# Transformer with two attention layers, squared-ReLU feed-forward and decision trees

A Trainium2 kernel in raw Bass, and a series of changes to it. Each change is traced through the code, then its result is given.

The kernel takes 16 sequences as `PAIRS` = 8 pairs and runs eight phases on each pair: attention in phases 0, 1, 4 and 5, a squared-ReLU feed-forward in 2 and 3, decision trees in 6 and 7. Each engine has its own program, and semaphores whose counts grow with the pair, phase and step order the engines. The tensor engine works in eight PSUM banks: in attention `bank[0]` and `bank[1]` take the score maxima, `bank[2]` to `bank[5]` the scores, `bank[6]` the weighted values, and `bank[6]` and `bank[7]`, at times with `bank[0]` and `bank[1]`, the transposes and projections. Operands are split into high and low fp16 parts, and `PRODUCTS` sums three of the four products. Work for the next phase or pair is interleaved with the current one, so a bank is reused as soon as a count shows that its reader is done.

## The inputs

The reference program's inputs, by name, type and shape:

~~~text
L0_attn_hidden_states: float32 [16, 512, 256]
L0_attn_w_q: float32 [256, 256]
L0_attn_w_k: float32 [256, 256]
L0_attn_w_v: float32 [256, 256]
L0_attn_w_o: float32 [256, 256]
L0_ffn_fast_b: float32 [16, 16]
L0_ffn_w_fc: float32 [1024, 256]
L0_ffn_w_proj: float32 [256, 1024]
L0_ffn_u: float32 [1024, 16]
L0_ffn_v: float32 [16, 256]
L0_ffn_gate: float32 []
L1_attn_qkv_w: float32 [768, 256]
L1_attn_qkv_b: float32 [768]
L1_attn_out_w: float32 [256, 256]
L1_attn_out_b: float32 [256]
L1_ffn_W_in: float32 [2040, 256]
L1_ffn_b_in: float32 [2040]
L1_ffn_W_out: float32 [256, 2040]
~~~

## The kernel

This version passes the check below. Parts that the changes do not touch are left out, as marked.

~~~python
import concourse.bass as bass
from concourse import mybir
from contextlib import ExitStack
import numpy as np
F32 = mybir.dt.float32
F16 = mybir.dt.float16
ACT = mybir.ActivationFunctionType
ALU = mybir.AluOpType
AX = mybir.AxisListType
P = 128
B, S, D = 16, 512, 256
T = S // P
KD = D // P
H = 16
HD = D // H
HH = P // HD
G = 4
NG = H // G
QSCALE = HD ** -0.5
BLK = 256
F0 = 1024
M0 = F0 // P
PAR, DEPTH = 8, 7
NODES = 2 ** (DEPTH + 1) - 1
INNER = 2 ** DEPTH - 1
LEAVES = NODES - INNER
EPS = 1e-5
RANK = 16
HI, LO = 0, 1
QPART = [HI, HI, LO]
KPART = [HI, LO, HI]
SLOTS = len(QPART)
WS = 64.0
HALF = 64
MROW = SLOTS * HD
NMR = 3 * (S // BLK)
KROWS = MROW + NMR
PAIR = 2
PAIRS = B // PAIR
PHASES = 8
ATT = {0: 0, 1: 1, 4: 2, 5: 3}
NATT = len(ATT)
UNITS = PAIR * M0
TREES = PAIR * PAR
LEAD = 7
ROWS = G * NMR
def build(nc, t, out):
    ctx = ExitStack()
    with ctx:
        def sb(name, shape, dt=F32):
            return ctx.enter_context(nc.sbuf_tensor(name, shape, dt))
        def sem(name):
            return ctx.enter_context(nc.semaphore(name))
# ... lines 54 to 108 left out
        def halves(q):
            return x[q][:].rearrange("p (a b) d -> p a (b d)", a=2)
        def flat(lo, hi):
            return pr[:, lo:hi, :].rearrange("p a s -> p (a s)")
# ... lines 113 to 120 left out
        ps = ctx.enter_context(nc.psum_tensor("ps", [P, 8, S], F32))
# ... lines 122 to 186 left out
        loads = [
            (raw_fc, t["wfcT"].rearrange("(k p) n -> p k n", p=P)),
            (raw_pr, t["wprT"].rearrange("(k p) n -> p k n", p=P)),
            (fbs, t["fast_b"]), (uTs, t["uT"]), (vs, t["v"]), (gate[:], t["gate"]),
            (idf[:], t["idf"]), (idb[:], t["idb"].bitcast(F16)),
            *((raw_attn[:, i], w.rearrange("(k p) n -> p k n", p=P)) for i, w in enumerate(
                (t["wq0"], t["wk0"], t["wv0"], t["wo0"], t["wqkvT"][:, 0:D], t["wqkvT"][:, D:2 * D], t["wqkvT"][:, 2 * D:3 * D], t["wo1T"]))),
# ... lines 194 to 200 left out
        ALL_IN = 16 * (len(loads) - PAIR)
        w_parts = [(raw_attn[:, 4 * l + i], w[l][:, HI], w[l][:, LO]) for l in range(2) for i, w in enumerate((wq, wk, wv, wo))]
        w_parts += [
            (raw_in, *(win[:, p].rearrange("p k a n -> p k (a n)") for p in (HI, LO))),
            (raw_out[0:INNER, :, 0, :], wout[0:INNER, HI, :, 0, :], wout[0:INNER, LO, :, 0, :]),
            (raw_out[0:LEAVES, :, 1, :], wout[0:LEAVES, HI, :, 1, :], wout[0:LEAVES, LO, :, 1, :]),
            (raw_fc, wfc[:, HI], wfc[:, LO]),
        ]
        TERN = 18
        NORM = {0: 0, 1: 1, 2: 2, 4: 3, 3: 4, 5: 5, 6: 6, 7: 7}
        DONE = {0: 0, 2: 1, 1: 2, 3: 3, 4: 4, 5: 5, 6: 6, 7: 7}
        T_BANK = {0: (7, 6), 1: (6, 7), 2: (1, 7), 3: (6, 7), 4: (0, 1), 5: (6, 7), 6: (1, 7), 7: (7, 6)}
        Q_BANK = {0: (6, 7, 6, 7), 1: (7, 7, 7, 7), 4: (0, 1, 6, 7), 5: (7, 7, 7, 7)}
        V_BANK = {0: (6, 7), 1: (7, 7), 4: (0, 1), 5: (7, 7)}
        N_BANK = {0: (7, 7, 7, 7), 1: (7, 0, 1, 7), 4: (7, 7, 7, 7), 5: (7, 6, 7, 6)}
        A_BANK = {0: (7, 0), 1: (0, 1), 4: (7, 0), 5: (7, 6)}
        P_BANK = {0: (1, 0), 1: (7, 6), 4: (1, 0), 5: (7, 6)}
        FFN = {2: 0, 3: 1, 6: 2, 7: 3}
        NFFN = len(FFN)
        def group_at(ph, g):
            return NG if ph % 2 and g == 0 else g
        def nat_h(ph):
            return h2 if ph == 1 else h[:]
        row_bank = bank[7].bitcast(F16)[0:ROWS]
        def sel_at(a, leaf):
            return bank[leaf if a < TREES - 4 else 6 + leaf]
        @block.sync
        def _(sp):
            for dst, src in loads[:-PAIR]:
                sp.dma_start(dst, src).then_inc(w_in, 16)
            for q in range(PAIR):
                sp.dma_start(*loads[len(loads) - PAIR + q]).then_inc(y_out[q], 16)
            def load(q, wrap):
                sp.dma_start(x[q][:], t["x"][bass.ds(wrap * PAIR + q, 1)].rearrange("o (t p) d -> p (o t) d", p=P)).then_inc(x_in[q], 16)
            load(0, 0)
            load(1, 0)
            sp.wait_ge(w_lo, len(w_parts))
            for half in range(2):
                sp.dma_start(kst[half * HALF + MROW:half * HALF + KROWS].rearrange("p q a s -> p (q a) s"),
                             t["krows"].bitcast(F16).rearrange("r (a s) -> r a s", a=H)).then_inc(krows_in, 16)
            def stack_up(n, ai, c):
                hf, (dst, slots) = c // 2, ((qst, QPART), (kst, KPART))[c % 2]
                for part in (HI, LO):
                    sp.wait_ge((qk_hi, qk_lo)[part], n * 4 + (c + 1))
                    for s in range(SLOTS):
                        if slots[s] == part:
                            for half in range(2):
                                sp.dma_start(dst[half * HALF + s * HD:half * HALF + (s + 1) * HD, ai % 2, hf * G:(hf + 1) * G, :],
                                             parts[half * HALF:(half + 1) * HALF, part, c, :]).then_inc(stack[hf], 16)
            def rows_up(n, ai, g):
                sp.wait_ge(mrow_sb, n * NG + (g + 1))
                for half in range(2):
                    sp.dma_start(qst[half * HALF + MROW:half * HALF + KROWS, ai % 2, 2 * g:2 * g + 2, :],
                                 nrow[half * (ROWS // 2):(half + 1) * (ROWS // 2), g % 2, :]).then_inc(mstack[g % 2], 16)
            def send(b, q):
                sp.wait_ge(x_upd, (b * PHASES + 6 + q) * 2 + 2)
                sp.dma_start(out[bass.ds(b * PAIR + q, 1)].rearrange("o (t p) d -> p (o t) d", p=P),
                             xs[q].rearrange("p a (b d) -> p (a b) d", b=2)).then_inc(y_out[q], 16)
            def replace(b, q):
                sp.wait_ge(ln_h, b * (PHASES * T) + (7 + q) * T)
                sp.dma_start(xs[q], halves(q)).then_inc(x_kept[q], 16)
                sp.wait_ge(x_kept[q], b * 16 + 16)
                if b + 1 < PAIRS:
                    load(q, b + 1)
            for c in range(4):
                stack_up(0, 0, c)
            rows_up(0, 0, 0)
            for b in range(PAIRS):
                more = b + 1 < PAIRS
                for ai in range(NATT):
                    n = b * NATT + ai
                    if ai % 2 == 0:
                        rows_up(n, ai, 1)
                        stack_up(n + 1, ai + 1, 0)
                        stack_up(n + 1, ai + 1, 1)
                        rows_up(n, ai, 2)
                        rows_up(n, ai, 3)
                        stack_up(n + 1, ai + 1, 2)
                        stack_up(n + 1, ai + 1, 3)
                        rows_up(n + 1, ai + 1, 0)
                    else:
                        for g in range(1, NG):
                            rows_up(n, ai, g)
                    if ai == 1:
                        for c in range(4):
# ... lines 286 to 307 left out
        def _(pool):
# ... lines 309 to 312 left out
            def rstd_of(b, ph):
                pool.wait_ge(ln_mv, (b * PHASES + NORM[ph]) * 7 + 7)
                nc.gpsimd.tensor_tensor(rstd[:], vpe[:], mhalf[:], ALU.pow).then_inc(ln_rstd, 1)
            def qk_low(n, c):
                pool.wait_ge(qk_sb, n * 4 + (c + 1))
                nc.gpsimd.tensor_tensor(parts[:, LO, c, :], qk[:, c % 2, :], parts[:, HI, c, :], ALU.subtract).then_inc(qk_lo, 1)
            def split_maxima(n, l, g):
                u, k = g % 2, n * (4 * NG) + 4 * g
                pool.wait_ge(max_rd, n * (H * T) + (g + 1) * (G * T))
                a = nmax[:, u] if l == 0 else nmax[:, u, :, 0:1, :].to_broadcast([P, T * 2, 2, 2])
                nc.gpsimd.tensor_tensor(np_[:, u, :, 0], a, zero[:].to_broadcast([P, T * 2, 2, 2]), ALU.add).then_inc(msplit, 1)
                pool.wait_ge(msplit, k + 1)
# ... lines 325 to 333 left out
            def square(b, c):
                pool.wait_ge(relu_rd, b * UNITS + (c + 1))
                nc.gpsimd.tensor_tensor(r2[:, c % 4, :], rr[:, c % 4, :], rr[:, c % 4, :], ALU.mult).then_inc(sq, 1)
            def square_low(b, c):
                pool.wait_ge(sq_hi, b * UNITS + (c + 1))
                nc.gpsimd.tensor_tensor(rlo[:, c % M0, :], r2[:, c % 4, :], rhi[:, c % M0, :], ALU.subtract).then_inc(sq_lo, 1)
# ... lines 340 to 343 left out
            def attention_even(b, ph):
                n, l = b * NATT + ATT[ph], ph // 4
                if l:
                    rstd_of(b, 5)
                split_maxima(n, l, 1)
                qk_low(n + 1, 0)
                split_maxima(n, l, 2)
                qk_low(n + 1, 1)
                split_maxima(n, l, 3)
                if l:
                    add_bias(b, 0)
                qk_low(n + 1, 2)
                split_maxima(n + 1, l, 0)
                qk_low(n + 1, 3)
            def attention_odd(b, ph):
                n, l = b * NATT + ATT[ph], ph // 4
                split_maxima(n, l, 1)
                split_maxima(n, l, 2)
                split_maxima(n, l, 3)
                if l:
                    add_bias(b, 1)
                rstd_of(b, ph + 1)
# ... lines 366 to 418 left out
        def _(act):
# ... lines 420 to 429 left out
            def hT_high(b, ph, k):
                act.wait_ge(hT_ps, (b * PHASES + NORM[ph]) * KD + (k + 1))
                nc.scalar.activation(hT[ph % 2][:, HI, k, :], bank[T_BANK[ph][k]], ACT.Copy).then_inc(hT_hi, 1)
            def qk_read(n, ph, c):
                l = ph // 4
# ... lines 435 to 437 left out
                src = bank[Q_BANK[ph][c]]
                nc.scalar.activation(parts[:, HI, c, :], src, ACT.Identity, scale=scale, bias=bias).then_inc(qk_hi, 1)
                if c >= 2:
                    act.wait_ge(qk_lo, n * 4 + (c - 1))
# ... lines 442 to 451 left out
            def out_read(n, ph, g):
                act.wait_ge(pv_step, n * H + (g + 1) * T)
                nc.scalar.activation(oT[:, group_at(ph, g), :], bank[6], ACT.Copy).then_inc(oT_sb, 1)
            def attn_high(n, ph, k):
                act.wait_ge(aT_ps, n * KD + (k + 1))
                nc.scalar.activation(hT[ph % 2][:, HI, k, :], bank[A_BANK[ph][k]], ACT.Copy).then_inc(aT_hi, 1)
            def exps(b, ph, s, hf):
                n, g = b * NATT + ATT[ph], s // G
# ... lines 460 to 465 left out
            def attention_even(b, ph):
                n, nxt = b * NATT + ATT[ph], ph + 1
                for s in range(H):
                    exps(b, ph, s, 0)
                    if s % G == 3 and s > 3:
                        out_read(n, ph, s // G - 1)
                    exps(b, ph, s, 1)
                    if s % G == 1:
                        row_read(*((n, (s + 3) // G) if s < 13 else (n + 1, 0)))
                    if s in (1, 2):
                        hT_high(b, nxt, s - 1)
                    if s in (3, 4):
                        qk_read(n + 1, nxt, s - 3)
                    if s in (7, 8) and nxt < 4:
                        values(n + 1, nxt, s - 7)
                    if s in (11, 12):
                        qk_read(n + 1, nxt, s - 9)
            def attention_odd(b, ph):
                n, nxt = b * NATT + ATT[ph], ph + 1
                for s in range(H):
                    exps(b, ph, s, 0)
                    if s == 3:
                        out_read(n - 1, ph - 1, NG - 1)
                    if s % G == 3 and s > 3:
                        out_read(n, ph, s // G - 1)
                    exps(b, ph, s, 1)
                    if s % G == 1 and s < 13:
                        row_read(n, (s + 3) // G)
                    if s in (8, 9):
                        attn_high(n - 1, ph - 1, s - 8)
                    if s == 14:
                        hT_high(b, nxt, 0)
                        hT_high(b, nxt, 1)
# ... lines 499 to 503 left out
            def square_high(b, c):
                act.wait_ge(sq, b * UNITS + (c + 1))
                nc.scalar.activation(rhi[:, c % M0, :], r2[:, c % 4, :], ACT.Copy).then_inc(sq_hi, 1)
# ... lines 507 to 588 left out
        def _(dve):
# ... lines 590 to 634 left out
            def stats_of(q, tt):
                nc.vector.bn_stats(stats[:, tt, :], x[q][:, tt, :]).then_inc(ln_stats, 1)
# ... lines 637 to 658 left out
            def hT_low(b, ph, k):
                dve.wait_ge(hT_hi, (b * PHASES + NORM[ph]) * KD + (k + 1))
                nc.vector.tensor_tensor(hT[ph % 2][:, LO, k, :], bank[T_BANK[ph][k]], hT[ph % 2][:, HI, k, :], ALU.subtract).then_inc(hT_lo, 1)
            def values(n, ph, j):
                dve.wait_ge(v_ps, n * 2 + (j + 1))
# ... lines 664 to 667 left out
            def maxima(n, l, e, tts):
                u, half, slot = e // G % 2, e % 2, e % G // 2
                for tt in tts:
                    dve.wait_ge(max_ps, n * (H * T) + (T * e + tt + 1))
                    if l == 0:
                        nc.vector.tensor_reduce(nmax[:, u, 2 * tt + half, :, slot], bank[tt % 2].rearrange("p (a s) -> p a s", s=BLK),
                                                AX.X, ALU.max, negate=True).then_inc(max_rd, 1)
                    else:
                        nc.vector.tensor_reduce(nmax[:, u, 2 * tt + half, 0, slot:slot + 1], bank[tt % 2],
                                                AX.X, ALU.max, negate=True).then_inc(max_rd, 1)
            def natural(n, ph, tt):
                nat = bank[N_BANK[ph][tt]].rearrange("p (a c) -> p a c", c=2 * HD)
                dve.wait_ge(nat_ps, n * T + (tt + 1))
                nc.vector.reciprocal(rden[:, tt, :], nat[:, :, HD]).then_inc(rden_sb, 1)
                dve.wait_ge(rden_sb, n * T + (tt + 1))
                nc.vector.tensor_tensor(nat_h(ph)[:, tt, :].rearrange("p (a d) -> p a d", d=HD), nat[:, :, 0:HD],
                                        rden[:, tt, :].rearrange("p (a o) -> p a o", o=1).to_broadcast([P, H, HD]),
                                        ALU.mult).then_inc(attn_sb, 1)
            def attn_low(n, ph, k):
                dve.wait_ge(aT_hi, n * KD + (k + 1))
                nc.vector.tensor_tensor(hT[ph % 2][:, LO, k, :], bank[A_BANK[ph][k]], hT[ph % 2][:, HI, k, :], ALU.subtract).then_inc(aT_lo, 1)
            def attn_residual(b, ph, half):
                q = ph % 2
# ... lines 691 to 713 left out
            def attention_even(b, ph):
                n, l, nxt = b * NATT + ATT[ph], ph // 4, ph + 1
                for s in range(H):
                    ahead = (n, l, s + LEAD) if s + LEAD < H else (n + 1, l, s + LEAD - H)
                    maxima(*ahead, (0, 1))
                    if s == 0 and l:
                        stats_after(b, 3, 0)
                        stats_after(b, 3, 1)
                    if s == 1 and l:
                        normalise(b, 5)
                    if s in (2, 3):
                        hT_low(b, nxt, s - 2)
                    if s in (8, 9) and l:
                        values(n + 1, nxt, s - 8)
                    maxima(*ahead, (2, 3))
                    if s == 0 and l:
                        moments(b, 5)
            def attention_odd(b, ph):
                n, l, nxt = b * NATT + ATT[ph], ph // 4, ph + 1
                for s in range(H):
                    if s + LEAD < H:
                        maxima(n, l, s + LEAD, (0, 1))
                    if s in (4, 5):
                        natural(n - 1, ph - 1, s - 4)
                    if s in (7, 8):
                        natural(n - 1, ph - 1, s - 5)
                    if s in (9, 10):
                        attn_low(n - 1, ph - 1, s - 9)
                    if s in (11, 12):
                        attn_residual(b, ph - 1, s - 11)
                        stats_after(b, ph - 1, s - 11)
                    if s == 12:
                        moments(b, nxt)
                        normalise(b, nxt)
                    if s == 15:
                        hT_low(b, nxt, 0)
                        hT_low(b, nxt, 1)
                    if s + LEAD < H:
                        maxima(n, l, s + LEAD, (2, 3))
# ... lines 753 to 762 left out
            for b in range(PAIRS):
# ... lines 764 to 802 left out
                n3, n4 = b * NATT + 3, (b + 1) * NATT
                def lead_tiles(i):
                    e, tt = lead[i]
                    maxima(n4, 0, e, (tt, tt + 1))
# ... lines 807 to 866 left out
        def _(pe):
# ... lines 868 to 871 left out
            for j in range(2):
                for k in range(KD):
                    i = mm(bank[j], onesf, wabs[:, k * F0 + j * S:k * F0 + (j + 1) * S], start=k == 0, stop=k == KD - 1)
                i.then_inc(mean_ps, 1)
            pe.wait_ge(abs_done, 2)
            for k in range(M0):
                i = mm(bank[2][:, 0:D], onesp, wabs[:, k * D:(k + 1) * D], start=k == 0, stop=k == M0 - 1)
            i.then_inc(mean_ps, 1)
            for j in range(2):
                mm(bank[4 + j][0:RANK], fbs, uTs[:, j * S:(j + 1) * S], start=True, stop=True).then_inc(g1_ps, 1)
            pe.wait_ge(g1_sb, 1)
            pe.wait_ge(tern, 1)
            for k in range(KD):
                for j in range(2):
                    mm(bank[[0, 6][k] + j], vs[:, k * P:(k + 1) * P], g1[:, j * S:(j + 1) * S],
                       start=True, stop=True).then_inc(low_ps, 1)
            pe.wait_ge(w_lo, len(w_parts))
            pe.wait_ge(krows_in, 32)
            PRODUCTS = ((HI, HI), (LO, HI), (HI, LO))
            def by_weight(out_ps, w, col, width, src, arrive=None):
                for k in range(KD):
                    if arrive:
                        arrive(k)
                    for i, (a, c) in enumerate(PRODUCTS):
                        ins = mm(out_ps, w[:, a, k, col:col + width], src[:, c, k, :], start=k + i == 0, stop=k == KD - 1 and i == 2)
                return ins
            def by_token(out_ps, w, tt, src):
                for k in range(KD):
                    for i, (a, c) in enumerate(PRODUCTS):
                        ins = mm(out_ps, src[:, c, k, tt * P:(tt + 1) * P], w[:, a, k, :], start=k + i == 0, stop=k == KD - 1 and i == 2)
                return ins
            def transposed(b, ph, k):
                m = b * PHASES + NORM[ph]
                pe.wait_ge(ln_h, m * T + T)
                for tt in range(T):
                    i = nc.tensor.transpose(bank[T_BANK[ph][k]][:, tt * P:(tt + 1) * P], h[:, tt, k * P:(k + 1) * P], idf[:])
                i.then_inc(hT_ps, 1)
            def hT_read(b, ph, k):
                pe.wait_ge(hT_hi, (b * PHASES + NORM[ph]) * KD + (k + 1))
                pe.wait_ge(hT_lo, (b * PHASES + NORM[ph]) * KD + (k + 1))
            def qk_unit(n, ph, c, part=None):
                l, out_ps = ph // 4, bank[Q_BANK[ph][c]]
                for k in range(KD):
                    if part in (None, k):
                        for i, (a, d) in enumerate(PRODUCTS):
                            ins = mm(out_ps, (wq, wk)[c % 2][l][:, a, k, c // 2 * P:c // 2 * P + P], hT[ph % 2][:, d, k, :],
                                     start=k + i == 0, stop=k == KD - 1 and i == 2)
                if part in (None, KD - 1):
                    ins.then_inc(qk_ps, 1)
            def v_unit(n, ph, j, part=None):
                l = ph // 4
                for i in range(2):
                    if part in (None, i):
                        ins = by_token(bank[V_BANK[ph][j]][:, i * D:(i + 1) * D], wv[l], 2 * j + i, hT[ph % 2])
                if part in (None, 1):
                    ins.then_inc(v_ps, 1)
            def maxima(n, ai, e, tt, first=True):
                v = T * e + tt
                if first and e % (2 * G) == 0 and tt == 0:
# ... lines 931 to 933 left out
                lo, hi = e % 2 * HALF, e % 2 * HALF + MROW
                mm(bank[tt % 2], qst[lo:hi, ai % 2, e // 2, tt * P:(tt + 1) * P], kst[lo:hi, ai % 2, e // 2, :],
                   start=True, stop=True).then_inc(max_ps, 1)
            def maxima_rows(n, g):
                pe.wait_ge(msplit, n * (4 * NG) + 4 * (g + 1))
                for tt in range(T):
                    i = nc.tensor.transpose(row_bank[:, tt * P:(tt + 1) * P], npart[:, g % 2, tt, :], idb[:])
                i.then_inc(mrow_ps, 1)
            def scores(n, ai, s, kt):
                lo, hi = s % 2 * HALF, s % 2 * HALF + KROWS
                i = mm(bank[2 + kt], kst[lo:hi, ai % 2, s // 2, kt * P:(kt + 1) * P], qst[lo:hi, ai % 2, s // 2, :], start=True, stop=True)
                if kt % 2:
                    i.then_inc(exp_ps, 1)
            def weighted(n, ai, g, kt):
                if kt == 0 and not (ai == 0 and g == 0):
                    pe.wait_ge(oT_sb, n * NG + g)
                if kt == 0 and g == 0:
                    pe.wait_ge(v_sb, n * 2 + 2)
                pe.wait_ge(exp_rd, n * (2 * H) + (2 * (G * g + G - 1) + kt // 2 + 1))
                for j in range(G):
                    i = mm(bank[6][32 * j:32 * j + 32], vn[:, ai % 2, kt, G * g + j, :], probs[:, g % 2, kt, j, :],
                           start=kt == 0, stop=kt == T - 1)
                i.then_inc(pv_step, 1)
            def natural(n, ph, tt):
                for g in range(NG):
                    i = nc.tensor.transpose(bank[N_BANK[ph][tt]][:, g * P:(g + 1) * P], oT[:, group_at(ph, g), tt * P:(tt + 1) * P], idf[:])
                i.then_inc(nat_ps, 1)
            def attn_T(n, ph, k):
                for tt in range(T):
                    i = nc.tensor.transpose(bank[A_BANK[ph][k]][:, tt * P:(tt + 1) * P], nat_h(ph)[:, tt, k * P:(k + 1) * P], idf[:])
                i.then_inc(aT_ps, 1)
            def projected(n, ph, half):
                for i in range(2):
                    ins = by_token(bank[P_BANK[ph][half]][:, i * D:(i + 1) * D], wo[ph // 4], 2 * half + i, hT[ph % 2])
                ins.then_inc(proj_ps, 1)
            def pair_of_tiles(b, ph, n, ahead, s, hf):
                for kt in (2 * hf, 2 * hf + 1):
                    if ahead:
                        maxima(*ahead, kt)
                    if kt % 2 == 0:
                        if s == 0:
                            if ph % 2:
                                pe.wait_ge(exp_rd, n * (2 * H) + (hf - 1))
                            if ph == 4 and hf:
                                pe.wait_ge(scl_mul, b * (2 * PAIR) + 2 * PAIR)
                        else:
                            pe.wait_ge(exp_rd, n * (2 * H) + (2 * s + hf - 1))
                    scores(n, ATT[ph], s, kt)
            def attention_even(b, ph):
                ai, nxt = ATT[ph], ph + 1
                n = b * NATT + ai
                for s in range(H):
                    ahead = (n, ai, s + LEAD) if s + LEAD < H else (n + 1, ai + 1, s + LEAD - H)
                    if s % G == 0:
                        g = s // G
                        pe.wait_ge(mstack[g % 2], n * (2 * 32) + 32 * (g // 2 + 1))
                    pair_of_tiles(b, ph, n, ahead, s, 0)
                    if s >= G:
                        weighted(n, ai, s // G - 1, s % G)
                    pair_of_tiles(b, ph, n, ahead, s, 1)
                    if s == 1:
                        maxima_rows(n, 1)
                        transposed(b, nxt, 0)
                    if s == 2:
                        pe.wait_ge(mrow_sb, n * NG + 2)
                        transposed(b, nxt, 1)
                    if s == 3:
                        hT_read(b, nxt, 0)
                        hT_read(b, nxt, 1)
                        qk_unit(n + 1, nxt, 0)
                    if s == 4:
                        pe.wait_ge(qk_sb, (n + 1) * 4 + 1)
                        qk_unit(n + 1, nxt, 1)
                    if s == 5:
                        pe.wait_ge(qk_sb, (n + 1) * 4 + 2)
                        maxima_rows(n, 2)
                    if s == 6:
                        pe.wait_ge(mrow_sb, n * NG + 3)
                        v_unit(n + 1, nxt, 0, 0)
                    if s == 7:
                        v_unit(n + 1, nxt, 0, 1)
                    if s == 8:
                        pe.wait_ge(v_sb, (n + 1) * 2 + 1)
                        v_unit(n + 1, nxt, 1)
                    if s == 9:
                        pe.wait_ge(v_sb, (n + 1) * 2 + 2)
                        maxima_rows(n, 3)
                    if s == 10:
                        pe.wait_ge(mrow_sb, n * NG + 4)
                        qk_unit(n + 1, nxt, 2, 0)
                    if s == 11:
                        qk_unit(n + 1, nxt, 2, 1)
                    if s == 12:
                        pe.wait_ge(qk_sb, (n + 1) * 4 + 3)
                        qk_unit(n + 1, nxt, 3)
                    if s == 13:
                        pe.wait_ge(qk_sb, (n + 1) * 4 + 4)
                        maxima_rows(n + 1, 0)
            def attention_odd(b, ph):
                ai, nxt = ATT[ph], ph + 1
                n = b * NATT + ai
                for s in range(H):
                    ahead = (n, ai, s + LEAD) if s + LEAD < H else None
                    if s % G == 0:
                        g = s // G
                        pe.wait_ge(mstack[g % 2], n * (2 * 32) + 32 * (g // 2 + 1))
                    pair_of_tiles(b, ph, n, ahead, s, 0)
                    if s < G:
                        weighted(n - 1, ai - 1, NG - 1, s)
                    else:
                        weighted(n, ai, s // G - 1, s % G)
                    pair_of_tiles(b, ph, n, ahead, s, 1)
                    if s == 1:
                        maxima_rows(n, 1)
                    if s == 3:
                        pe.wait_ge(mrow_sb, n * NG + 2)
                        pe.wait_ge(oT_sb, n * NG)
                        natural(n - 1, ph - 1, 0)
                    if s == 4:
                        pe.wait_ge(attn_sb, (n - 1) * T + 1)
                        natural(n - 1, ph - 1, 1)
                    if s == 5:
                        pe.wait_ge(attn_sb, (n - 1) * T + 2)
                        maxima_rows(n, 2)
                    if s == 6:
                        pe.wait_ge(mrow_sb, n * NG + 3)
                        natural(n - 1, ph - 1, 2)
                    if s == 7:
                        pe.wait_ge(attn_sb, (n - 1) * T + 3)
                        natural(n - 1, ph - 1, 3)
                    if s == 8:
                        pe.wait_ge(attn_sb, (n - 1) * T + T)
                        attn_T(n - 1, ph - 1, 0)
                    if s == 9:
                        pe.wait_ge(max_rd, n * (H * T) + H * T)
                        attn_T(n - 1, ph - 1, 1)
                        pe.wait_ge(aT_lo, (n - 1) * KD + 1)
                        maxima_rows(n, 3)
                    if s == 10:
                        pe.wait_ge(aT_hi, (n - 1) * KD + KD)
                        pe.wait_ge(aT_lo, (n - 1) * KD + KD)
                        projected(n - 1, ph - 1, 0)
                    if s == 11:
                        projected(n - 1, ph - 1, 1)
                    if s == 14:
                        pe.wait_ge(mrow_sb, n * NG + NG)
                        transposed(b, nxt, 0)
                        transposed(b, nxt, 1)
            def hidden(b, c):
                if c not in (0, 1):
                    pe.wait_ge(relu_rd, b * UNITS + (c - 1))
                arrive = None
                if c % M0 == 0:
                    def arrive(k):
                        hT_read(b, 2 + c // M0, k)
                by_weight(bank[2 + c % 2], wfc, c % M0 * P, P, hT[c // M0], arrive).then_inc(fc_ps, 1)
            def project(b, c):
                k = c % M0
                pe.wait_ge(sq_lo, b * UNITS + (c + 1))
                for tt in range(T):
                    for part in (rhi, rlo):
                        i = mm(bank[4 + tt // 2][:, tt % 2 * D:(tt % 2 + 1) * D], part[:, k, tt * P:(tt + 1) * P], wpt[:, k, :],
                               start=k == 0 and tt % 2 == 0 and part is rhi, stop=k == M0 - 1 and part is rlo, skip_group_check=True)
                    if k == M0 - 1 and tt % 2:
                        i.then_inc(acc_ps, 1)
# ... lines 1099 to 1104 left out
                        def arrive(k):
                            hT_read(b, 6 + a // PAR, k)
                    by_weight(bank[2 + leaf][0:rows], win[:, :, :, a % PAR, :], leaf * INNER, rows, hT[a // PAR], arrive).then_inc(lg_ps, 1)
            def select(b, a):
                pe.wait_ge(dec_sb, b * TREES + (a + 1))
                if a >= 1:
                    pe.wait_ge(masked_sb, b * (2 * TREES) + 2 * a)
                for leaf, rows in ((0, INNER), (1, LEAVES)):
                    mm(sel_at(a, leaf)[0:rows], anc[:, leaf * INNER:leaf * INNER + rows], dec[0:INNER, a % 2, :],
                       start=True, stop=True).then_inc(sel_ps, 1)
            def tree_sum(b, a):
                c = a % PAR
                for leaf, rows in ((0, INNER), (1, LEAVES)):
                    pe.wait_ge(mlo_sb, b * (2 * TREES) + (2 * a + leaf + 1))
                    for tt in range(T):
                        for j, (part, w) in enumerate(((mhi, HI), (mhi, LO), (mlo, HI))):
                            i = mm(bank[4 + tt // 2][:, tt % 2 * D:(tt % 2 + 1) * D], part[0:rows, a % 2, leaf, tt * P:(tt + 1) * P],
                                   wout[0:rows, w, c, leaf, :], start=c == 0 and leaf == 0 and j == 0 and tt % 2 == 0,
                                   stop=c == PAR - 1 and leaf == 1 and j == 2, skip_group_check=True)
                        if c == PAR - 1 and leaf == 1 and tt % 2:
                            i.then_inc(acc_ps, 1)
# ... lines 1126 to 1140 left out
            for e in range(LEAD):
                for tt in range(T):
                    maxima(0, 0, e, tt, False)
                if e == 4:
                    pe.wait_ge(qk_sb, 4)
                    maxima_rows(0, 0)
            for b in range(PAIRS):
                more = b + 1 < PAIRS
# ... lines 1149 to 1151 left out
                weighted(n1, 1, NG - 1, 0)
                hidden(b, 0)
                weighted(n1, 1, NG - 1, 1)
                hidden(b, 1)
                weighted(n1, 1, NG - 1, 2)
                hidden(b, 2)
                weighted(n1, 1, NG - 1, 3)
                project(b, 0)
                hidden(b, 3)
                project(b, 1)
                pe.wait_ge(oT_sb, n1 * NG + NG)
                natural(n1, 1, 0)
                natural(n1, 1, 1)
                natural(n1, 1, 2)
                hidden(b, 4)
                project(b, 2)
                pe.wait_ge(attn_sb, n1 * T + 1)
                natural(n1, 1, 3)
                for c in range(5, M0):
                    hidden(b, c)
                    project(b, c - 2)
                project(b, 6)
                project(b, 7)
                pe.wait_ge(attn_sb, n1 * T + T)
                attn_T(n1, 1, 0)
                attn_T(n1, 1, 1)
                pe.wait_ge(aT_hi, n1 * KD + KD)
                pe.wait_ge(aT_lo, n1 * KD + KD)
                projected(n1, 1, 0)
                projected(n1, 1, 1)
                transposed(b, 4, 0)
                transposed(b, 4, 1)
                hT_read(b, 4, 0)
                hT_read(b, 4, 1)
                qk_unit(n2, 4, 0)
                qk_unit(n2, 4, 1)
                transposed(b, 3, 0)
                transposed(b, 3, 1)
                pe.wait_ge(qk_sb, n2 * 4 + 1)
                v_unit(n2, 4, 0)
                pe.wait_ge(qk_sb, n2 * 4 + 2)
                v_unit(n2, 4, 1)
                hT_read(b, 3, 0)
                qk_unit(n2, 4, 2)
                hT_read(b, 3, 1)
                qk_unit(n2, 4, 3)
                hidden(b, 8)
                hidden(b, 9)
                hidden(b, 10)
                project(b, 8)
                lead = [(e, tt) for e in range(LEAD) for tt in (0, 2)]
                def lead_tiles(n, ai, i):
                    e, tt = lead[i]
                    maxima(n, ai, e, tt)
                    maxima(n, ai, e, tt + 1)
                pe.wait_ge(v_sb, n2 * 2 + 2)
                lead_tiles(n2, 2, 0)
                hidden(b, 11)
                lead_tiles(n2, 2, 1)
                project(b, 9)
                lead_tiles(n2, 2, 2)
                hidden(b, 12)
                lead_tiles(n2, 2, 3)
                project(b, 10)
                lead_tiles(n2, 2, 4)
                hidden(b, 13)
                lead_tiles(n2, 2, 5)
                project(b, 11)
                lead_tiles(n2, 2, 6)
                hidden(b, 14)
                lead_tiles(n2, 2, 7)
                project(b, 12)
                lead_tiles(n2, 2, 8)
                hidden(b, 15)
                lead_tiles(n2, 2, 9)
                project(b, 13)
                lead_tiles(n2, 2, 10)
                project(b, 14)
                lead_tiles(n2, 2, 11)
                project(b, 15)
                pe.wait_ge(qk_sb, n2 * 4 + 4)
                maxima_rows(n2, 0)
                lead_tiles(n2, 2, 12)
                lead_tiles(n2, 2, 13)
                attention_even(b, 4)
                attention_odd(b, 5)
                n3, n4 = b * NATT + 3, (b + 1) * NATT
                weighted(n3, 3, NG - 1, 0)
                for a in range(TREES):
                    logits(b, a)
                    if a == 0:
                        weighted(n3, 3, NG - 1, 1)
                    if a == 1:
                        weighted(n3, 3, NG - 1, 2)
                        weighted(n3, 3, NG - 1, 3)
                    if a == 2:
                        pe.wait_ge(oT_sb, n3 * NG + NG)
                        natural(n3, 5, 0)
                        natural(n3, 5, 1)
                    if a == 3:
                        pe.wait_ge(attn_sb, n3 * T + T)
                        attn_T(n3, 5, 0)
                        attn_T(n3, 5, 1)
                    if a == 4:
                        pe.wait_ge(aT_hi, n3 * KD + KD)
                        pe.wait_ge(aT_lo, n3 * KD + KD)
                        projected(n3, 5, 0)
                    if a == 6:
                        transposed(b, 7, 0)
                        transposed(b, 7, 1)
                    if more and a == 8:
                        transposed(b + 1, 0, 0)
                        transposed(b + 1, 0, 1)
                    if more and a == 9:
                        hT_read(b + 1, 0, 0)
                        hT_read(b + 1, 0, 1)
                        qk_unit(n4, 0, 0)
                    if more and a == 10:
                        pe.wait_ge(qk_sb, n4 * 4 + 1)
                        v_unit(n4, 0, 0)
                    if more and a == 11:
                        pe.wait_ge(v_sb, n4 * 2 + 1)
                        qk_unit(n4, 0, 2)
                    if more and a >= 13:
                        lead_tiles(n4, 0, 2 + 3 * (a - 13))
                    if a == PAR + 2:
                        pe.wait_ge(x_upd, (b * PHASES + 6) * 2 + 2)
                    if a >= 2:
                        tree_sum(b, a - 2)
                    if a == 2:
                        pe.wait_ge(attn_sb, n3 * T + 1)
                        natural(n3, 5, 2)
                        pe.wait_ge(attn_sb, n3 * T + 2)
                        natural(n3, 5, 3)
                    if a == 4:
                        projected(n3, 5, 1)
                    if more and a == 9:
                        qk_unit(n4, 0, 1)
                    if more and a == 10:
                        pe.wait_ge(qk_sb, n4 * 4 + 2)
                        v_unit(n4, 0, 1)
                    if more and a == 11:
                        pe.wait_ge(v_sb, n4 * 2 + 2)
                        qk_unit(n4, 0, 3)
                    if more and a == 12:
                        pe.wait_ge(masked_sb, b * (2 * TREES) + 2 * a)
                        pe.wait_ge(qk_sb, n4 * 4 + 4)
                    if more and a >= 12:
                        lead_tiles(n4, 0, 0 if a == 12 else 3 + 3 * (a - 13))
                    select(b, a)
                    if more and a >= 12:
                        lead_tiles(n4, 0, 1 + 3 * (a - 12))
                tree_sum(b, TREES - 2)
                if more:
                    lead_tiles(n4, 0, 11)
                pe.wait_ge(masked_sb, b * (2 * TREES) + 2 * TREES)
                if more:
                    maxima_rows(n4, 0)
                tree_sum(b, TREES - 1)
                if more:
                    lead_tiles(n4, 0, 12)
                    lead_tiles(n4, 0, 13)
                pe.wait_ge(x_upd, (b + 1) * (2 * PHASES))
def bits(c):
    return c.astype(np.float16).view(np.uint16)
def constants():
    anc = np.zeros((INNER, NODES), np.float32)
    right = np.zeros(NODES, np.float32)
    for node in range(NODES):
        c = node
        while c:
            parent = (c - 1) // 2
            turn = c - 2 * parent - 1
            anc[parent, node] = 1.0 if turn else -1.0
            right[node] += turn
            c = parent
    thr = np.zeros((P, 2), np.float32)
    thr[:INNER, 0] = right[:INNER]
    thr[:LEAVES, 1] = right[INNER:]
    krows = np.zeros((NMR, H, S), np.float32)
    for r in range(NMR):
        blk = r % (S // BLK)
        krows[r, :, blk * BLK:(blk + 1) * BLK] = 1.0
    return {"anc": bits(anc), "thr": thr, "krows": bits(krows.reshape(NMR, H * S)),
            "idf": np.eye(P, dtype=np.float32), "idb": bits(np.eye(P, dtype=np.float32))}
def by_feature(w):
    return w.reshape(-1, H // HH, HH // 2, 2, HD).transpose(0, 1, 3, 4, 2).reshape(-1, D)
def kernel(**inp):
# ... lines 1340 to 1364 left out
    for name, v in data.items():
        arrays[f"in_{name}"] = np.ascontiguousarray(v)
        t[name] = nc.dram_tensor(f"in_{name}", v.shape, mybir.dt.from_np(v.dtype), kind="ExternalInput").ap()
    out = nc.dram_tensor("out_0", (B, S, D), F32, kind="ExternalOutput").ap()
# ... lines 1369 to 1372 left out
~~~

## The check

Each version is built for the chip and then run in the instruction-level simulator with its race detector on. The run must end, and the outputs must be finite and agree with the reference within bounds. A version can fail by a data race (a PSUM bank conflict among them), a semaphore race, a deadlock, NaN or inf, wrong values, a read of memory that it has not written, or a refusal by the build. The simulator fills memory that was never written with NaN and refuses most reads of bytes that still belong to an earlier tile.

## Change 1, to the kernel above

This one passes the check and is taken as given; later changes start from it.

~~~diff
--- before.py
+++ after.py
@@ -966,6 +966,9 @@
                 for i in range(2):
                     ins = by_token(bank[P_BANK[ph][half]][:, i * D:(i + 1) * D], wo[ph // 4], 2 * half + i, hT[ph % 2])
                 ins.then_inc(proj_ps, 1)
+            def keep_going(k, free):
+                for _ in range(k):
+                    mm(free, idb[:], wfc[:, HI, 0, 0:S], start=True, stop=True)
             def pair_of_tiles(b, ph, n, ahead, s, hf):
                 for kt in (2 * hf, 2 * hf + 1):
                     if ahead:
@@ -990,7 +993,11 @@
                     pair_of_tiles(b, ph, n, ahead, s, 0)
                     if s >= G:
                         weighted(n, ai, s // G - 1, s % G)
+                    elif s < 2:
+                        keep_going(3, bank[6])
                     pair_of_tiles(b, ph, n, ahead, s, 1)
+                    if s == 0:
+                        keep_going(2, bank[6])
                     if s == 1:
                         maxima_rows(n, 1)
                         transposed(b, nxt, 0)
@@ -1170,11 +1177,13 @@
                 for c in range(5, M0):
                     hidden(b, c)
                     project(b, c - 2)
+                keep_going(2, bank[2])
                 project(b, 6)
                 project(b, 7)
                 pe.wait_ge(attn_sb, n1 * T + T)
                 attn_T(n1, 1, 0)
                 attn_T(n1, 1, 1)
+                keep_going(5, bank[2])
                 pe.wait_ge(aT_hi, n1 * KD + KD)
                 pe.wait_ge(aT_lo, n1 * KD + KD)
                 projected(n1, 1, 0)
@@ -1309,8 +1318,11 @@
                     maxima_rows(n4, 0)
                 tree_sum(b, TREES - 1)
                 if more:
+                    keep_going(2, bank[6])
                     lead_tiles(n4, 0, 12)
+                    keep_going(4, bank[6])
                     lead_tiles(n4, 0, 13)
+                    keep_going(2, bank[6])
                 pe.wait_ge(x_upd, (b + 1) * (2 * PHASES))
 def bits(c):
     return c.astype(np.float16).view(np.uint16)
~~~

## Change 2, on top of change 1

~~~diff
--- before.py
+++ after.py
@@ -993,8 +993,8 @@
                     pair_of_tiles(b, ph, n, ahead, s, 0)
                     if s >= G:
                         weighted(n, ai, s // G - 1, s % G)
-                    elif s < 2:
-                        keep_going(3, bank[6])
+                    else:
+                        keep_going(2, bank[6])
                     pair_of_tiles(b, ph, n, ahead, s, 1)
                     if s == 0:
                         keep_going(2, bank[6])
@@ -1188,8 +1188,10 @@
                 pe.wait_ge(aT_lo, n1 * KD + KD)
                 projected(n1, 1, 0)
                 projected(n1, 1, 1)
+                keep_going(7, bank[2])
                 transposed(b, 4, 0)
                 transposed(b, 4, 1)
+                keep_going(6, bank[2])
                 hT_read(b, 4, 0)
                 hT_read(b, 4, 1)
                 qk_unit(n2, 4, 0)
@@ -1237,11 +1239,15 @@
                 lead_tiles(n2, 2, 10)
                 project(b, 14)
                 lead_tiles(n2, 2, 11)
+                keep_going(3, bank[2])
                 project(b, 15)
                 pe.wait_ge(qk_sb, n2 * 4 + 4)
                 maxima_rows(n2, 0)
+                keep_going(3, bank[2])
                 lead_tiles(n2, 2, 12)
+                keep_going(4, bank[2])
                 lead_tiles(n2, 2, 13)
+                keep_going(4, bank[2])
                 attention_even(b, 4)
                 attention_odd(b, 5)
                 n3, n4 = b * NATT + 3, (b + 1) * NATT
~~~

The change issues two `bank[6]` fillers in each of the first `G` steps of `attention_even`, and adds `bank[2]` fillers around `transposed(b, 4, ...)` and the last `lead_tiles`. Two things are to be checked: whether `hidden(b, 14)` in `bank[2]` has been read before the fillers ahead of `project(b, 15)`, and whether `transposed(b, nxt, 0)` in `bank[6]` stays intact until `hT_high` and `hT_low` read it.

`hidden(b, c)` writes `bank[2 + c % 2]`, so `hidden(b, 14)` lies in `bank[2]`. `project(b, 14)` stands ahead of the fillers and waits for `sq_lo` at `b * UNITS + 15`. `square_low`, `square_high` and `square` carry that back through `sq_hi` and `sq` to `relu_rd` at `b * UNITS + 15`, the read of `hidden(b, 14)`. This place holds.

`T_BANK[1]` and `T_BANK[5]` are `(6, 7)`, so `transposed(b, nxt, 0)`, issued at the end of step 1, fills `bank[6]`. The tensor engine first waits on its readers' own counts, `hT_hi` and `hT_lo`, in `hT_read(b, nxt, 0)`, at the end of step 3. The new `else` branch also issues fillers in steps 2 and 3.

At step 2 the tiles ahead of the filler wait for `exp_rd` at `n * (2 * H) + 3`, which is `exps` of step 1, half 0. The scalar engine calls `hT_high(b, nxt, 0)` only after `exps(b, ph, 1, 1)`, so that count does not cover it. The filler's write and the read of `bank[6]` are unordered: the Trainium skill's page "PSUM — Partial Sum Buffer" calls this a collision, and the transpose can be overwritten unread.

Verdict: it fails with a data race.

Result: the version failed with a data race.

~~~text
PsumBankConflict: PSUM bank conflict (core 0): Activation READ(ps) and the earlier PE WRITE(ps) both use PSUM bank 6, partitions 0-31, and nothing orders them: the earlier instruction is PE instruction #142 and engine Activation is only synchronized with PE instructions through #136. Two engines may not access one 2048-byte PSUM bank within the same 32-partition quadrant at the same time, reads included and whether or not their bytes overlap (here partitions 0-127 on PE and 0-127 on Activation): the bank is one single-ported RAM per partition and the hardware does not arbitrate. On trn2 the NEFF runs to completion and NRT reports TRAINIUM_NC_ERROR_TYPE_PSUM_COLLISION (NRT_EXEC_COMPLETED_WITH_ERR, code 1004), a colliding read can return corrupted data and a colliding Activation or DVE write is mostly dropped; measured for every pairing of a PE write, an Activation read or write and a DVE read or write in one block, clean across quadrants and across banks. Order the two with a semaphore wait, or put them on different banks. (neuron-cc's scheduler fences such pairs, in a pass concourse does not run; Tile serializes the accesses to each PSUM bank.)
[cut]
~~~

## Change 3, on top of change 1

~~~diff
--- before.py
+++ after.py
@@ -1188,8 +1188,10 @@
                 pe.wait_ge(aT_lo, n1 * KD + KD)
                 projected(n1, 1, 0)
                 projected(n1, 1, 1)
+                keep_going(7, bank[2])
                 transposed(b, 4, 0)
                 transposed(b, 4, 1)
+                keep_going(6, bank[2])
                 hT_read(b, 4, 0)
                 hT_read(b, 4, 1)
                 qk_unit(n2, 4, 0)
@@ -1237,11 +1239,15 @@
                 lead_tiles(n2, 2, 10)
                 project(b, 14)
                 lead_tiles(n2, 2, 11)
+                keep_going(3, bank[2])
                 project(b, 15)
                 pe.wait_ge(qk_sb, n2 * 4 + 4)
                 maxima_rows(n2, 0)
+                keep_going(3, bank[2])
                 lead_tiles(n2, 2, 12)
+                keep_going(4, bank[2])
                 lead_tiles(n2, 2, 13)
+                keep_going(4, bank[2])
                 attention_even(b, 4)
                 attention_odd(b, 5)
                 n3, n4 = b * NATT + 3, (b + 1) * NATT
@@ -1268,20 +1274,20 @@
                     if a == 6:
                         transposed(b, 7, 0)
                         transposed(b, 7, 1)
-                    if more and a == 8:
+                    if a == 8:
                         transposed(b + 1, 0, 0)
                         transposed(b + 1, 0, 1)
-                    if more and a == 9:
+                    if a == 9:
                         hT_read(b + 1, 0, 0)
                         hT_read(b + 1, 0, 1)
                         qk_unit(n4, 0, 0)
-                    if more and a == 10:
+                    if a == 10:
                         pe.wait_ge(qk_sb, n4 * 4 + 1)
                         v_unit(n4, 0, 0)
-                    if more and a == 11:
+                    if a == 11:
                         pe.wait_ge(v_sb, n4 * 2 + 1)
                         qk_unit(n4, 0, 2)
-                    if more and a >= 13:
+                    if a >= 13:
                         lead_tiles(n4, 0, 2 + 3 * (a - 13))
                     if a == PAR + 2:
                         pe.wait_ge(x_upd, (b * PHASES + 6) * 2 + 2)
@@ -1294,35 +1300,29 @@
                         natural(n3, 5, 3)
                     if a == 4:
                         projected(n3, 5, 1)
-                    if more and a == 9:
+                    if a == 9:
                         qk_unit(n4, 0, 1)
-                    if more and a == 10:
+                    if a == 10:
                         pe.wait_ge(qk_sb, n4 * 4 + 2)
                         v_unit(n4, 0, 1)
-                    if more and a == 11:
+                    if a == 11:
                         pe.wait_ge(v_sb, n4 * 2 + 2)
                         qk_unit(n4, 0, 3)
-                    if more and a == 12:
+                    if a == 12:
                         pe.wait_ge(masked_sb, b * (2 * TREES) + 2 * a)
                         pe.wait_ge(qk_sb, n4 * 4 + 4)
-                    if more and a >= 12:
+                    if a >= 12:
                         lead_tiles(n4, 0, 0 if a == 12 else 3 + 3 * (a - 13))
                     select(b, a)
-                    if more and a >= 12:
+                    if a >= 12:
                         lead_tiles(n4, 0, 1 + 3 * (a - 12))
                 tree_sum(b, TREES - 2)
-                if more:
-                    lead_tiles(n4, 0, 11)
+                lead_tiles(n4, 0, 11)
                 pe.wait_ge(masked_sb, b * (2 * TREES) + 2 * TREES)
-                if more:
-                    maxima_rows(n4, 0)
+                maxima_rows(n4, 0)
                 tree_sum(b, TREES - 1)
-                if more:
-                    keep_going(2, bank[6])
-                    lead_tiles(n4, 0, 12)
-                    keep_going(4, bank[6])
-                    lead_tiles(n4, 0, 13)
-                    keep_going(2, bank[6])
+                lead_tiles(n4, 0, 12)
+                lead_tiles(n4, 0, 13)
                 pe.wait_ge(x_upd, (b + 1) * (2 * PHASES))
 def bits(c):
     return c.astype(np.float16).view(np.uint16)
~~~

The change adds `bank[2]` fillers in the middle of the batch loop, drops the `bank[6]` fillers at its tail, and removes the tensor engine's `more` guards on next-pair work. Two things are to be checked: whether `ln_h` reaches the count that `transposed(b + 1, 0, 0)` awaits in every iteration, the last included, and whether `hidden(b, 14)` in `bank[2]` has been read before the fillers ahead of `project(b, 15)`.

`transposed(b + 1, 0, 0)` waits for `ln_h` at `m * T + T`, with `m` equal to `(b + 1) * PHASES + NORM[0]`. At `b` = 7, `m` is 64 and the count is 260. `NORM` numbers eight normalisations a pair, `T` = 4 counts each, so phase 7 of pair 7 ends at 63 * 4 + 4 = 256. Counts 257 to 260 belong to a pair 8. Its rows never arrive, because `replace` calls `load(q, b + 1)` only under `if b + 1 < PAIRS`, and 8 < 8 is false. The tensor engine stops for good at `a == 8`.

That call stands ahead of `tree_sum(b, 6)` and `select(b, 8)`. `sel_ps` stays at 7 * 32 + 16 = 240, so tree 8 gets no selection. `tree_sum(b, 7)`, which raises `acc_ps`, is never issued, so phase 6 is not finished and `send(7, 0)` stays in its wait on `x_upd`.

`hidden(b, 14)` is in `bank[2]`. `project(b, 14)`, ahead of the fillers, waits for `sq_lo` at `b * UNITS + 15`, which follows `relu_rd` at the same count, its read. That place holds, but the program does not end.

Verdict: it deadlocks.

Result: the version deadlocked.

~~~text
DeadlockException: Deadlock detected!
simulate(): machine quiescent with 54 timeline(s) still parked — deadlock:
  core 0 I-1589: parked on SemWait { wait: SyncWait { sync_type: semaphore, id: 153, ant_name: Some("x_upd"), wait_mode: sem_ge_imm, wait_value: Some(126), wait_reg: None }, receive_overhead_ns: 0 }
  core 0 I-17454: parked on SemWait { wait: SyncWait { sync_type: semaphore, id: 162, ant_name: Some("sel_ps"), wait_mode: sem_ge_imm, wait_value: Some(241), wait_reg: None }, receive_overhead_ns: 11 }
  core 0 I-3974: parked on SemWait { wait: SyncWait { sync_type: semaphore, id: 164, ant_name: Some("mhi_sb"), wait_mode: sem_ge_imm, wait_value: Some(241), wait_reg: None }, receive_overhead_ns: 35 }
[cut]
~~~

## Change 4, on top of change 1

~~~diff
--- before.py
+++ after.py
@@ -1188,8 +1188,10 @@
                 pe.wait_ge(aT_lo, n1 * KD + KD)
                 projected(n1, 1, 0)
                 projected(n1, 1, 1)
+                keep_going(7, bank[2])
                 transposed(b, 4, 0)
                 transposed(b, 4, 1)
+                keep_going(6, bank[2])
                 hT_read(b, 4, 0)
                 hT_read(b, 4, 1)
                 qk_unit(n2, 4, 0)
@@ -1237,11 +1239,15 @@
                 lead_tiles(n2, 2, 10)
                 project(b, 14)
                 lead_tiles(n2, 2, 11)
+                keep_going(3, bank[2])
                 project(b, 15)
                 pe.wait_ge(qk_sb, n2 * 4 + 4)
                 maxima_rows(n2, 0)
+                keep_going(3, bank[2])
                 lead_tiles(n2, 2, 12)
+                keep_going(4, bank[2])
                 lead_tiles(n2, 2, 13)
+                keep_going(4, bank[2])
                 attention_even(b, 4)
                 attention_odd(b, 5)
                 n3, n4 = b * NATT + 3, (b + 1) * NATT
~~~

The change adds `keep_going` fillers into `bank[2]` around `transposed(b, 4, ...)`, before `project(b, 15)`, and around the last two `lead_tiles` calls before `attention_even(b, 4)`. Two things are to be checked: whether `hidden(b, 14)` in `bank[2]` has been read before the fillers ahead of `project(b, 15)`, and whether `bank[2]` holds nothing unread at the fillers around `transposed(b, 4, ...)`.

`hidden(b, c)` writes `bank[2 + c % 2]`: `hidden(b, 14)` is in `bank[2]`, `hidden(b, 15)` in `bank[3]`. Ahead of the fillers, `project(b, 14)` waits for `sq_lo` at `b * UNITS + 15`. `square_low(b, 14)` raises it after `sq_hi` reaches 15 past the base, `square_high` after `sq`, and `square` after `relu_rd` at `b * UNITS + 15`, so `hidden(b, 14)` has been read. `project` accumulates in `bank[4]` and `bank[5]`. By the Trainium skill's page "PSUM — Partial Sum Buffer" a starting matmul clears written bits in its own bank only, so these sums stay whole. The later fillers follow `project(b, 15)`, and `scores` then starts `bank[2]` afresh.

Around `transposed(b, 4, ...)`, the last result in `bank[2]` is `hidden(b, 6)`. `project(b, 6)` has already waited for `sq_lo` at `b * UNITS + 7`, which by the same links follows its read. `projected(n1, 1, ...)` uses banks 7 and 6, and `T_BANK[4]` is `(0, 1)`. The next result there is `hidden(b, 8)`, behind the fillers on the same engine, and its reader needs `fc_ps` from it. No reader meets a filler.

Verdict: it passes the check.

Result: the version passed the check.
